# A change to a kernel

A Trainium2 kernel in raw Bass. Each change is traced through the code before it is run; then its result is given, and at the end why.

## The inputs

From the reference program:

~~~python
kernel_name = 'mk_xattn_ffn_d1_seqx_r4_71cc5c'
~~~

The reference program's inputs, by name, type and shape:

~~~text
x: float32 [4, 1024, 256]
ctx_768: float32 [4, 64, 192]
L0_xattn_Wq: float32 [256, 1024]
L0_xattn_Wk: float32 [192, 1024]
L0_xattn_Wv: float32 [192, 1024]
L0_xattn_Wo: float32 [1024, 256]
L0_xattn_bo: float32 [256]
L0_ffn_gate_w: float32 [8, 256]
L0_ffn_gate_b: float32 [8]
L0_ffn_w1: float32 [8, 256, 352]
L0_ffn_b1: float32 [8, 352]
L0_ffn_w3: float32 [8, 256, 352]
L0_ffn_b3: float32 [8, 352]
L0_ffn_w2: float32 [8, 352, 256]
L0_ffn_b2: float32 [8, 256]
L0_ffn_sw1: float32 [256, 352]
L0_ffn_sb1: float32 [352]
L0_ffn_sw3: float32 [256, 352]
L0_ffn_sb3: float32 [352]
L0_ffn_sw2: float32 [352, 256]
L0_ffn_sb2: float32 [256]
~~~

## The kernel

This version passes the check below. Parts that the changes do not touch are left out, as marked.

~~~python
from contextlib import ExitStack
import concourse.bass as bass
from concourse import mybir
F32 = mybir.dt.float32
F32R = mybir.dt.float32r
BF16 = mybir.dt.bfloat16
I32 = mybir.dt.int32
ALU = mybir.AluOpType
ACT = mybir.ActivationFunctionType
AX = mybir.AxisListType
P = 128
BANK = 512
PADS = P
LN_EPS = 1e-5
LOWEST = -3.0e38
def wait(eng, sem, n):
    if not isinstance(n, int) or n > 0:
        eng.wait_ge(sem, n)
def xattn_moe(nc, x, ctx, Wq, Wk, Wv, Wo, bo, gate_w, gate_b, w1, b1, w3, b3, w2, b2,
              sw1, sb1, sw3, sb3, sw2, sb2, out):
    B, N, D = x.shape
    _, NK, DC = ctx.shape
# ... lines 23 to 25 left out
    E, _, H = w1.shape
    E_DVE = E // 2
    TOP = 2
    T = B * N
    NT = T // P
    TPB = N // P
    KD = D // P
# ... lines 33 to 38 left out
    H3 = 3 * P
    KH = H3 // P
    HR = H - (KH - 1) * P
    NU = TOP * NT + E - 1
    assert HK == 2 * BANK and BK == 2 * P and D == 2 * P and NK == 64 and HR < P
    x_rows = x.rearrange("b n d -> (b n) d")
    xn2_dram = nc.dram_tensor("xn2_scratch", [T + PADS, D], F32, kind="Internal").ap()
    x2_dram = nc.dram_tensor("x2_scratch", [T, D], F32, kind="Internal").ap()
    slots_dram = nc.dram_tensor("slots_scratch", [P * NU, 2], I32, kind="Internal").ap()
    stack = ExitStack()
    with stack:
        def sb(name, shape, dt, on=stack):
            return on.enter_context(nc.sbuf_tensor(name, shape, dt))
        def sem(name):
            return stack.enter_context(nc.semaphore(name))
# ... lines 54 to 62 left out
        expert_of = sb("expert_of", [P, NU], I32)
        step_experts = sb("step_experts", [P, NU + 4], I32)
        slots = sb("slots", [P, NU, 2], I32)
        idx_in = sb("idx_in", [P, 2, 1], I32)
        idx_out = sb("idx_out", [P, 2, 1], I32)
        ws13h = sb("ws13h", [P, KD, 2 * H], F32R)
        ws2h = sb("ws2h", [P, KH, D], F32R)
        raw = ExitStack()
# ... lines 71 to 73 left out
        ws13l = sb("ws13l", [P, KD, 2 * H], F32R)
        ws2l = sb("ws2l", [P, KH, D], F32R)
        bs13 = sb("bs13", [P, 2 * H], F32)
# ... lines 77 to 82 left out
        raw = ExitStack()
# ... lines 84 to 105 left out
        raw = ExitStack()
# ... lines 107 to 134 left out
        w13h = sb("w13h", [P, E, KD, 2 * H], F32R)
        w2h = sb("w2h", [P, E, KH, D], F32R)
        raw = ExitStack()
        w2_raw = sb("w2_raw", [P, E, KH, D], F32, raw)
        w13_raw = sb("w13_raw", [P, E, KD, 2 * H], F32, raw)
        raw.close()
        w2l = sb("w2l", [P, E, KH, D], F32R)
# ... lines 142 to 149 left out
        chosen = sb("chosen", [P, NT, E], BF16, math)
# ... lines 151 to 154 left out
        w13l = sb("w13l", [P, E, KD, 2 * H], F32R)
        b13 = sb("b13", [P, E, 2 * H], F32)
        xrow = sb("xrow", [P, 2, D], F32)
        x2row = sb("x2row", [P, 2, D], F32)
        uxTh = sb("uxTh", [P, 2, D], F32R)
        uxTl = sb("uxTl", [P, 2, D], F32R)
        hid = sb("hid", [P, 2, H3], F32)
# ... lines 162 to 176 stand in the diff
            return ap.bitcast(F32)
        def sems(name):
            return [sem(name + "_even"), sem(name + "_odd")]
        def before(t):
            return 16 * (t // 2)
# ... lines 182 to 186 left out
        small_in = sem("small_in")
# ... lines 188 to 195 left out
        hid_one = sem("hid_one")
        pad2_zero = sem("pad2_zero")
# ... lines 198 to 214 left out
        xTh_ok = sem("xTh_ok")
        xTl_ok = sem("xTl_ok")
# ... lines 217 to 229 left out
        x2_ok = sem("x2_ok")
# ... lines 231 to 241 left out
        lg_ok = sem("lg_ok")
# ... lines 243 to 245 left out
        chosen_ok = sem("chosen_ok")
        rank_ok = sem("rank_ok")
        slot_ok = sem("slot_ok")
        eid_ok = sem("eid_ok")
        scat_out = sem("scat_out")
        slots_in = sem("slots_in")
# ... lines 252 to 255 left out
        raw_in = sem("raw_in")
        w_hi = sem("w_hi")
# ... lines 258 to 298 stand in the diff
        plan = [("C", 0, 0), ("C", 0, 1), ("W", 0, 0), ("K", 0, 0)]
        for j in range(NJ):
# ... lines 301 to 314 left out
        def s_bank(p):
            return (1, 6)[p]
# ... lines 317 to 323 stand in the diff
                    sp.dma_start(xin[:, (par + 1) % 2, :], x_rows[bass.ts(t, P), :]).then_inc(x_in[(par + 1) % 2], 16)
                t = s - 5
                if has(t, NT):
                    wait(sp, xn2_ok, t + 1)
                    sp.dma_start(xn2_dram[bass.ts(t, P), :], xn2[:, (par + 1) % 2, :]).then_inc(xn2_out[(par + 1) % 2], 16)
                t = s - 4
                if has(t, NT):
                    wait(sp, x2_ok, t + 1)
                    sp.dma_start(x2_dram[bass.ts(t, P), :], x2[:, par, :]).then_inc(x2_out[par], 16)
                t = s - 2
                if has(t, NT):
# ... lines 335 to 341 stand in the diff
            sp.dma_start(wq_sb[:, :, :], Wq.rearrange("(k p) n -> p k n", p=P)).then_inc(wq_in, 16)
            for i, (lo, n) in enumerate(KC):
                sp.dma_start(wv_raw[0:n, i, :], Wv[lo:lo + n, :]).then_inc(wv_in, 16)
            sp.dma_start(wo_raw[:, :, :], Wo.rearrange("(j p) d -> p j d", p=P)).then_inc(wo_in, 16)
            sp.dma_start(ws13[:, :, 0:H], sw1.rearrange("(k p) h -> p k h", p=P)).then_inc(sw_in, 16)
            sp.dma_start(ws13[:, :, H:2 * H], sw3.rearrange("(k p) h -> p k h", p=P)).then_inc(sw_in, 16)
            sp.wait_ge(raw2_zero, 1)
# ... lines 349 to 355 stand in the diff
            for half in xn2_out + x2_out:
                sp.wait_ge(half, before(NT))
# ... lines 358 to 392 stand in the diff
            pool.wait_ge(id_ok, 1)
            pool.affine_select(out=ident[:, :], in_=ident[:, :], compare_op=ALU.not_equal, fill=1.0, base=0,
                               pattern=[[-1, P]], channel_multiplier=1).then_inc(id_ok, 1)
            pool.memset(ws2[:, KH - 1, :], 0.0).then_inc(raw2_zero, 1)
# ... lines 397 to 399 left out
            pool.iota(record[:, :, :, 0], pattern=[[P, NT], [0, TOP]], base=0, channel_multiplier=1).then_inc(const_ok, 1)
            pool.memset(slots[:, :, 1], 0).then_inc(const_ok, 1)
# ... lines 402 to 408 stand in the diff
                    wait(pool, mv1_ok, t + 1)
                    wait(pool, nm1_ok, t - 1)
                    wait(pool, xn_ok, t - 1)
                    pool.tensor_tensor(rs1[:, p, 0:1], mv1[:, p, 1:2], eps[:, :], ALU.add).then_inc(eps1_ok, 1)
                    wait(pool, eps1_ok, t + 1)
                    pool.tensor_tensor(rs1[:, p, 1:2], rs1[:, p, 0:1], minus_half[:, :], ALU.pow).then_inc(rstd1_ok, 1)
                t = s - 5
                if has(t, NT):
                    p = (par + 1) % 2
                    wait(pool, mv2_ok, t + 1)
                    wait(pool, nm2_ok, t - 1)
                    wait(pool, xn2_ok, t - 1)
                    pool.tensor_tensor(rs2[:, p, 0:1], mv2[:, p, 1:2], eps[:, :], ALU.add).then_inc(eps2_ok, 1)
                    wait(pool, eps2_ok, t + 1)
                    pool.tensor_tensor(rs2[:, p, 1:2], rs2[:, p, 0:1], minus_half[:, :], ALU.pow).then_inc(rstd2_ok, 1)
                t = s - 2
                if has(t, NT):
                    p = par
                    wait(pool, inv_ok, t + 1)
                    heads = prob[:, p, :].rearrange("p (h k) -> p h k", k=NK)
                    pool.tensor_tensor(heads, heads, hinv[:, p, :].unsqueeze(2).to_broadcast([P, HEADS, NK]),
                                       ALU.mult).then_inc(norm_ok, 1)
                t = s - 3
                if has(t, NT):
# ... lines 433 to 439 stand in the diff
                    last = pool.tensor_tensor(low, raw, f32(high), ALU.subtract)
                last.then_inc(pre_w_lo, 1)
            pool.wait_ge(small_in, 96)
# ... lines 443 to 445 left out
            pool.memset(ones[:, :], 1.0).then_inc(const_ok, 1)
# ... lines 447 to 465 left out
            pool.memset(hid[:, :, H:H + 1], 1.0).then_inc(hid_one, 1)
            pool.dma_start(xn2_dram[T:T + PADS, :], yrow[:, 0, :]).then_inc(pads_out, 16)
            pool.dma_start(out[T:T + PADS, :], yrow[:, 0, :]).then_inc(pads_out, 16)
            pool.wait_ge(table_out, 16)
            pool.wait_ge(slot_ok, 1)
            for t in range(NT):
                for k in range(TOP):
                    pool.indirect_dma_start(slots_dram, bass.IndirectOffsetOnAxis(ap=slot[:, k, t:t + 1], axis=0),
                                            record[:, t, k, :], None).then_inc(scat_out, 16)
            with pool.Fori(E_DVE, E) as e:
                one = bass.ds(e, 1)
                wait(pool, w_hi, 3 * e + 3)
                for k in range(KD):
                    pool.tensor_tensor(w13l[:, one, k, :], w13_raw[:, one, k, :], f32(w13h[:, one, k, :]),
                                       ALU.subtract).then_inc(w_lo_pool, 1)
                flat = [a[:, one, :, :].rearrange("p e c d -> p (e c d)") for a in (w2l, w2_raw, w2h)]
# ... lines 482 to 512 stand in the diff
            act.dma_start(bo_bc[:, :], bo.rearrange("(a d) -> a d", a=1).to_broadcast([P, D])).then_inc(small_in, 16)
            act.dma_start(gateb_bc[:, :], gate_b.rearrange("(a d) -> a d", a=1).to_broadcast([P, E])).then_inc(small_in, 16)
            for k in range(KD):
                act.dma_start(gateT[:, k, :], gate_w[:, k * P:(k + 1) * P].rearrange("e p -> p e"),
# ... lines 517 to 523 stand in the diff
                    wait(act, T2_ok, t + 1)
                    wait(act, R_ok, t - 1)
                    act.activation(xn2T[:, p, :], ps[:, 0, 0:D], ACT.Copy).then_inc(xn2T_ok, 1)
                t = s - 5
                if has(t, NT):
# ... lines 529 to 532 left out
                    act.activation(xn2[:, p, :], x2[:, p, :], ACT.Identity, bias=nm2[:, p, :],
                                   scale=rs2[:, p, 1:2]).then_inc(xn2_ok, 1)
                t = s + 1
                if has(t, NT):
# ... lines 537 to 539 left out
                    act.activation(xn[:, p, :], xin[:, p, :], ACT.Identity, bias=nm1[:, p, :],
                                   scale=rs1[:, p, 1:2]).then_inc(xn_ok, 1)
# ... lines 542 to 555 left out
                if has(t, NT):
# ... lines 557 to 560 left out
                    for h in range(HS, HEADS):
                        act.activation(prob[:, p, h * NK:(h + 1) * NK], ps[:, s_bank(p) + h // 8, h % 8 * NK:(h % 8 + 1) * NK],
                                       ACT.Exp, bias=nmax[:, p, h - HS:h - HS + 1], scale=SCALE,
# ... lines 564 to 570 stand in the diff
            def high(kind, j):
# ... lines 572 to 611 left out
                    leave(c, Uh[:, 2 * i:2 * i + 2, j, :], bank.rearrange("p (b d) -> p b d", b=2)).then_inc(pre_act, 1)
# ... lines 613 to 670 stand in the diff
                    wait(dve, exp_ok, t + 1)
                    dve.tensor_reduce(hsum[:, p, 0:HS], heads(prob[:, p, 0:HS * NK]), AX.X, ALU.add).then_inc(sum_ok, 1)
# ... lines 673 to 730 left out
                if has(t, NT):
# ... lines 732 to 736 left out
                    dve.tensor_tensor(x2[:, p, :], ps[:, 5, 0:D], xres[:, p, :], ALU.add).then_inc(x2_ok, 1)
                    wait(dve, x2_ok, t + 1)
                    dve.bn_stats(st2[:, p, :], x2[:, p, :]).then_inc(st2_ok, 1)
                    wait(dve, st2_ok, t + 1)
                    wait(dve, rstd2_ok, t - 1)
# ... lines 742 to 748 stand in the diff
            for v in (vTh, vTl):
# ... lines 750 to 752 left out
            for c, (kind, j, i) in enumerate(plan):
# ... lines 754 to 775 left out
                else:
                    last = dve.tensor_tensor(Ul[:, 2 * i:2 * i + 2, j, :], bank.rearrange("p (b d) -> p b d", b=2),
                                             f32(Uh[:, 2 * i:2 * i + 2, j, :]), ALU.subtract)
# ... lines 779 to 790 stand in the diff
                ins.then_inc(rt, 1)
                dve.wait_ge(rt, linked[0])
            def over_e(ap):
                return ap.unsqueeze(2).to_broadcast([P, NT, E])
            dve.wait_ge(lg_ok, NT)
# ... lines 796 to 805 left out
            for k, mark in enumerate((first, second)):
# ... lines 807 to 812 left out
                if k == 0:
                    link(dve.scalar_tensor_tensor(out=biased[:, :, :], in0=mark[:, :, :], scalar=LOWEST,
                                                  in1=biased[:, :, :], op0=ALU.mult, op1=ALU.add))
            dve.tensor_tensor(chosen[:, :, :], first[:, :, :], second[:, :, :], ALU.add).then_inc(chosen_ok, 1)
# ... lines 817 to 828 stand in the diff
            link(dve.tensor_reduce(tiles, mA[:, :, :].rearrange("p t e -> p (t e)").rearrange("p (e t) -> p e t", e=E),
                                   AX.X, ALU.add))
            ee = mB[:, 0:E, :]
            link(dve.tensor_tensor(ee, upto[:, :, :], tiles.unsqueeze(1).to_broadcast([P, E, E]), ALU.mult))
# ... lines 833 to 839 stand in the diff
                link(dve.tensor_reduce(v32[:, 5 + k, :], mA[:, :, :], AX.X, ALU.add))
            link(dve.tensor_copy(slot[:, :, :], v32[:, 5:5 + TOP, :]))
            link(dve.tensor_scalar(slot_col[:, :, :], slot[:, :, :], 7, None, ALU.logical_shift_right))
# ... lines 843 to 848 stand in the diff
            link(dve.tensor_reduce(passed, big[:, :, :], AX.X, ALU.add))
            link(dve.tensor_scalar(expert_of[:, :], passed, float(E - 1), None, ALU.min))
            link(dve.memset(step_experts[:, :], 0))
# ... lines 852 to 907 stand in the diff
            def product(out, stationary, moving, n):
# ... lines 909 to 946 left out
                last.then_inc(pre_pe, 1)
# ... lines 948 to 954 stand in the diff
                                   lambda k, part: (xTh, xTl)[part][:, p, k * P:(k + 1) * P],
# ... lines 956 to 958 left out
                if has(t, NT):
                    wait(pe, xTl_ok, t + 1)
# ... lines 961 to 1003 left out
                if has(t, NT):
                    p = (par + 1) % 2
                    wait(pe, xn2_ok, t + 1)
                    wait(pe, lg_ok, t)
                    wait(pe, xTl_ok, s + 1 if has(s, NT) else NT)
                    for k in range(KD):
# ... lines 1010 to 1079 stand in the diff
def kernel(**inputs):
    import numpy as _np
# ... lines 1082 to 1095 left out
~~~

## The check

Each version is built for the chip and then run in the instruction-level simulator with its race detector on. The run must end, and the outputs must be finite and agree with the reference within bounds. A version can fail by a data race, a semaphore race, a deadlock, NaN or inf, wrong values, a read of memory that it has not written, or a refusal by the build. The simulator fills memory that was never written with NaN and refuses most reads of bytes that still belong to an earlier tile.

## Change 1, to the kernel above

~~~diff
--- before.py
+++ after.py
@@ -162,15 +162,13 @@
         hTh = sb("hTh", [P, H3], F32R)
         hTl = sb("hTl", [P, H3], F32R)
         yrow = sb("yrow", [P, 2, D], F32)
-        early = ExitStack()
-        logits = sb("logits", [P, NT, E], F32, early)
-        tri = sb("tri", [P, P], BF16, early)
-        ones = sb("ones", [P, P], BF16, early)
-        pref = sb("pref", [P, E], F32, early)
-        upto = sb("upto", [P, E, E], F32, early)
-        tile128 = sb("tile128", [P, NT], F32, early)
-        unit_no = sb("unit_no", [P, NU], F32, early)
-        early.close()
+        logits = sb("logits", [P, NT, E], F32)
+        tri = sb("tri", [P, P], BF16)
+        ones = sb("ones", [P, P], BF16)
+        pref = sb("pref", [P, E], F32)
+        upto = sb("upto", [P, E, E], F32)
+        tile128 = sb("tile128", [P, NT], F32)
+        unit_no = sb("unit_no", [P, NU], F32)
         uv = sb("uv", [P, 2, H], F32)
         ps = stack.enter_context(nc.psum_tensor("ps", [P, 8, BANK], F32))
         def f32(ap):
@@ -258,41 +256,62 @@
         w_lo = sem("w_lo")
         w_lo_pool = sem("w_lo_pool")
         b13_in = sem("b13_in")
-        class Unit:
-            def __init__(self, name):
-                self.row_in = sems(name + "_row_in")
-                self.X_ok = sem(name + "_X_ok")
-                self.xTh_ok = sem(name + "_xTh_ok")
-                self.xTl_ok = sem(name + "_xTl_ok")
-                self.UV_ok = sem(name + "_UV_ok")
-                self.bias_ok = sem(name + "_bias_ok")
-                self.z_ok = sem(name + "_z_ok")
-                self.h_ok = sem(name + "_h_ok")
-                self.H_ok = sem(name + "_H_ok")
-                self.hTh_ok = sem(name + "_hTh_ok")
-                self.hTl_ok = sem(name + "_hTl_ok")
-                self.Y_ok = sem(name + "_Y_ok")
-                self.y_ok = sem(name + "_y_ok")
-                self.y_out = sems(name + "_y_out")
-                self.x2_in = sems(name + "_x2_in")
-        sh = Unit("shared")
-        ro = Unit("routed")
-        def steps(eng, n, lead, lag, body, extra=0, skip=0, begun=None, per=2):
+        row_in = sems("row_in")
+        X_ok = sem("X_ok")
+        uxTh_ok = sem("uxTh_ok")
+        uxTl_ok = sem("uxTl_ok")
+        UV_ok = sem("UV_ok")
+        bias_ok = sem("bias_ok")
+        z_ok = sem("z_ok")
+        h_ok = sem("h_ok")
+        H_ok = sem("H_ok")
+        hTh_ok = sem("hTh_ok")
+        hTl_ok = sem("hTl_ok")
+        Y_ok = sem("Y_ok")
+        x2row_in = sems("x2row_in")
+        sum_row_ok = sem("sum_row_ok")
+        y_ok = sem("y_ok")
+        y_out = sems("y_out")
+        NALL = NT + NU
+        def steps(eng, n, lead, lag, body, begun=None, per=2):
             s0 = (lag + 2) // 2 * 2
             s1 = s0 + (n - lead - s0) // per * per
             for s in range(-lead if begun is None else begun, s0):
+                body(s, s % 2)
+            loop(eng, s0, s1, body, per)
+            for s in range(s1, n + lag):
+                body(s, s % 2)
+        def loop(eng, start, end, body, per):
+            with eng.Fori(0, (end - start) // per) as k:
+                for i in range(per):
+                    body(per * k + (start + i), i % 2)
+        def expert_steps(eng, body, begun=0, per=4, weights=(0, 0), weight=None):
+            s0, lag = 6, 4
+            w0 = s0 + weights[0]
+            w1 = w0 + 2 * weights[1]
+            s1 = w1 + (NT - w1) // per * per
+            r0 = NT + lag + 2
+            r1 = r0 + (NALL - r0) // per * per
+            def shared(s, par):
+                body(s, par, False)
+            for s in range(begun, s0):
                 body(s, s % 2, None)
-            def loop(start, end, numbered=False):
-                with eng.Fori(0, (end - start) // per) as k:
+            if weights[0]:
+                loop(eng, s0, w0, shared, per)
+            if weights[1]:
+                with eng.Fori(0, (w1 - w0) // per) as k:
                     for i in range(per):
-                        body(per * k + (start + i), i % 2, per // 2 * k + i // 2 if numbered and i % 2 else None)
-            if skip:
-                loop(s0, s0 + 2 * skip)
-            if extra:
-                loop(s0 + 2 * skip, s0 + 2 * (skip + extra), True)
-            loop(s0 + 2 * (skip + extra), s1)
-            for s in range(s1, n + lag):
+                        shared(per * k + (w0 + i), i % 2)
+                        if i % 2:
+                            weight(per // 2 * k + i // 2)
+            loop(eng, w1, s1, shared, per)
+            for s in range(s1, r0):
                 body(s, s % 2, None)
+            loop(eng, r0, r1, lambda s, par: body(s, par, True), per)
+            for s in range(r1, NALL + lag):
+                body(s, s % 2, True)
+        def is_routed(t, routed):
+            return t >= NT if routed is None else routed
         def has(t, n):
             return not isinstance(t, int) or 0 <= t < n
         halves = [(slice(0, DH), 0), (slice(DH, P), 1)]
@@ -317,7 +336,7 @@
         block = stack.enter_context(nc.Block())
         @block.sync
         def _(sp):
-            def tile_step(s, par, _):
+            def tile_step(s, par):
                 t = s + 3
                 if has(t, NT):
                     wait(sp, xn_ok, t - 1)
@@ -335,7 +354,7 @@
                     wait(sp, x2_ok, t - 1)
                     sp.dma_start(xres[:, par, :], x_rows[bass.ts(t, P), :]).then_inc(xres_in[par], 16)
             for s in (-3, -2):
-                tile_step(s, s % 2, None)
+                tile_step(s, s % 2)
             sp.dma_start(ctx_sb[:, :, :], ctx.rearrange("b s c -> (b s) c").rearrange("(r p) c -> p r c", p=P)).then_inc(ctx_in, 16)
             for i, (lo, n) in enumerate(KC):
                 sp.dma_start(wk_raw[0:n, i, :], Wk[lo:lo + n, :]).then_inc(wk_in, 16)
@@ -349,7 +368,7 @@
             sp.dma_start(ws2[:, 0:KH - 1, :], sw2[0:(KH - 1) * P, :].rearrange("(c p) d -> p c d", p=P)).then_inc(sw_in, 16)
             sp.dma_start(ws2[0:HR, KH - 1, :], sw2[(KH - 1) * P:H, :]).then_inc(sw_in, 16)
             sp.dma_start(ws2[HR:HR + 1, KH - 1, :], sb2.rearrange("(a d) -> a d", a=1)).then_inc(sw_in, 16)
-            tile_step(-1, 1, None)
+            tile_step(-1, 1)
             sp.wait_ge(pre_pe, NPRE)
             sp.wait_ge(pre_dve, NPRE)
             steps(sp, NT, 3, 5, tile_step, begun=0, per=6)
@@ -358,35 +377,47 @@
             sp.wait_ge(O_ok, NT)
             sp.wait_ge(lg_ok, NT)
             sp.wait_ge(x2_ok, NT)
-            sp.dma_start(b13[:, :, 0:H], b1.rearrange("(a e) h -> a e h", a=1).to_broadcast([P, E, H])).then_inc(b13_in, 16)
-            sp.dma_start(b13[:, :, H:2 * H], b3.rearrange("(a e) h -> a e h", a=1).to_broadcast([P, E, H])).then_inc(b13_in, 16)
-            def shared_step(s, par, e):
+            def shared_step(s, par):
                 t = s + 2
                 if has(t, NT):
-                    wait(sp, sh.X_ok, t - 1)
-                    sp.dma_start(xrow[:, par, :], xn2_dram[bass.ts(t, P), :]).then_inc(sh.row_in[par], 16)
+                    wait(sp, X_ok, t - 1)
+                    sp.dma_start(xrow[:, par, :], xn2_dram[bass.ts(t, P), :]).then_inc(row_in[par], 16)
                 t = s - 4
                 if has(t, NT):
-                    wait(sp, sh.y_ok, t + 1)
-                    sp.dma_start(out[bass.ts(t, P), :], yrow[:, par, :]).then_inc(sh.y_out[par], 16)
+                    wait(sp, sum_row_ok, t + 1)
+                    sp.dma_start(out[bass.ts(t, P), :], yrow[:, par, :]).then_inc(y_out[par], 16)
                 t = s - 2
                 if has(t, NT):
-                    wait(sp, sh.y_ok, t - 1)
-                    sp.dma_start(x2row[:, par, :], x2_dram[bass.ts(t, P), :]).then_inc(sh.x2_in[par], 16)
-                if e is not None:
-                    one = bass.ds(e, 1)
-                    sp.dma_start(w13_raw[:, one, :, 0:H], w1[one, :, :].rearrange("e (k p) h -> p e k h", p=P)).then_inc(raw_in, 16)
-                    sp.dma_start(w13_raw[:, one, :, H:2 * H], w3[one, :, :].rearrange("e (k p) h -> p e k h", p=P)).then_inc(raw_in, 16)
-                    sp.dma_start(w2_raw[:, one, 0:KH - 1, :], w2[one, 0:(KH - 1) * P, :].rearrange("e (c p) d -> p e c d", p=P)).then_inc(raw_in, 16)
-                    sp.dma_start(w2_raw[0:HR, one, KH - 1, :], w2[one, (KH - 1) * P:H, :].rearrange("e p d -> p e d")).then_inc(raw_in, 16)
-                    sp.dma_start(w2_raw[HR:HR + 1, one, KH - 1, :], b2[one, :].rearrange("e (a d) -> a e d", a=1)).then_inc(raw_in, 16)
-            sp.wait_ge(eid_ok, 1)
-            sp.wait_ge(pad2_zero, 1)
-            steps(sp, NT, 2, 4, shared_step, extra=E, per=4)
+                    wait(sp, sum_row_ok, t - 1)
+                    sp.dma_start(x2row[:, par, :], x2_dram[bass.ts(t, P), :]).then_inc(x2row_in[par], 16)
+            def weight(e):
+                sp.wait_ge(eid_ok, 1)
+                sp.wait_ge(pad2_zero, 1)
+                one = bass.ds(e, 1)
+                sp.dma_start(w13_raw[:, one, :, 0:H], w1[one, :, :].rearrange("e (k p) h -> p e k h", p=P)).then_inc(raw_in, 16)
+                sp.dma_start(w13_raw[:, one, :, H:2 * H], w3[one, :, :].rearrange("e (k p) h -> p e k h", p=P)).then_inc(raw_in, 16)
+                sp.dma_start(w2_raw[:, one, 0:KH - 1, :], w2[one, 0:(KH - 1) * P, :].rearrange("e (c p) d -> p e c d", p=P)).then_inc(raw_in, 16)
+                sp.dma_start(w2_raw[0:HR, one, KH - 1, :], w2[one, (KH - 1) * P:H, :].rearrange("e p d -> p e d")).then_inc(raw_in, 16)
+                sp.dma_start(w2_raw[HR:HR + 1, one, KH - 1, :], b2[one, :].rearrange("e (a d) -> a e d", a=1)).then_inc(raw_in, 16)
+                for i, b in enumerate((b1, b3)):
+                    sp.dma_start(b13[:, one, i * H:(i + 1) * H],
+                                 b[one, :].rearrange("(a e) h -> a e h", a=1).to_broadcast([P, 1, H])).then_inc(b13_in, 16)
+            for s in range(-2, 6):
+                shared_step(s, s % 2)
+            with sp.Fori(0, E // 2) as k:
+                for i in range(4):
+                    shared_step(4 * k + (6 + i), i % 2)
+                    if i % 2:
+                        weight(2 * k + i // 2)
+            w1_end = 6 + 2 * E
+            s1 = w1_end + (NT - 2 - w1_end) // 4 * 4
+            loop(sp, w1_end, s1, shared_step, 4)
+            for s in range(s1, NT + 4):
+                shared_step(s, s % 2)
             sp.wait_ge(scat_out, 16 * TOP * NT)
             sp.dma_start(slots[:, :, :], slots_dram.rearrange("(p n) c -> p n c", p=P)).then_inc(slots_in, 16)
-            sp.wait_ge(ro.y_out[0], before(NU + 1))
-            sp.wait_ge(ro.y_out[1], before(NU))
+            sp.wait_ge(y_out[0], before(NALL + 1))
+            sp.wait_ge(y_out[1], before(NALL))
         @block.gpsimd
         def _(pool):
             pool.memset(ident[:, :], 0.0).then_inc(id_ok, 1)
@@ -402,7 +433,7 @@
             pool.iota(slots[:, :, 0], pattern=[[0, NU]], base=T, channel_multiplier=1).then_inc(const_ok, 1)
             pool.wait_ge(const_ok, 5)
             pool.dma_start(slots_dram.rearrange("(p n) c -> p n c", p=P), slots[:, :, :]).then_inc(table_out, 16)
-            def tile_step(s, par, _):
+            def tile_step(s, par):
                 t = s + 1
                 if has(t, NT):
                     p = (par + 1) % 2
@@ -433,7 +464,7 @@
                     p = (par + 1) % 2
                     wait(pool, xres_in[p], before(t) + 16)
                     pool.tensor_tensor(xres[:, p, :], xres[:, p, :], bo_bc[:, :], ALU.add).then_inc(xb_ok, 1)
-            tile_step(-1, 1, None)
+            tile_step(-1, 1)
             for c, (kind, j) in enumerate(w_plan):
                 pool.wait_ge(pre_w_hi, c + 1)
                 for low, raw, high in zip(*(w_pieces(kind, j, name) for name in ("low", "raw", "high"))):
@@ -482,31 +513,30 @@
                 pool.tensor_tensor(flat[0], flat[1], f32(flat[2]), ALU.subtract).then_inc(w_lo_pool, 1)
             pool.wait_ge(pads_out, 32)
             pool.wait_ge(slots_in, 16)
-            pool.wait_ge(sh.X_ok, NT)
-            def routed_step(s, par, _):
+            def routed_step(s, par):
                 t = s - 4
                 if has(t, NU):
                     p = par
                     if isinstance(t, int) and t == 0:
-                        for half in sh.y_out:
+                        for half in y_out:
                             pool.wait_ge(half, before(NT))
-                    wait(pool, ro.y_out[1 - p], before(t + 1))
+                    wait(pool, y_out[1 - p], before(NT + t + 1))
                     pool.tensor_copy(idx_out[:, p, :], slots[:, bass.ds(t, 1), 0]).then_inc(idx_out_ok, 1)
                     wait(pool, idx_out_ok, t + 1)
-                    wait(pool, ro.y_ok, t + 1)
+                    wait(pool, y_ok, t + 1)
                     pool.sem_inc(waited_pool, 1)
                     pool.indirect_dma_start(out, bass.IndirectOffsetOnAxis(ap=idx_out[:, p, :], axis=0),
-                                            yrow[:, p, :], None, compute_op=ALU.add).then_inc(ro.y_out[p], 16)
+                                            yrow[:, p, :], None, compute_op=ALU.add).then_inc(y_out[p], 16)
                 t = s + 2
                 if has(t, NU):
                     p = par
-                    wait(pool, ro.row_in[p], before(t))
+                    wait(pool, row_in[p], before(NT + t))
                     pool.tensor_copy(idx_in[:, p, :], slots[:, bass.ds(t, 1), 0]).then_inc(idx_in_ok, 1)
                     wait(pool, idx_in_ok, t + 1)
-                    wait(pool, ro.X_ok, t - 1)
+                    wait(pool, X_ok, NT + t - 1)
                     pool.sem_inc(waited_pool, 1)
                     pool.indirect_dma_start(xrow[:, p, :], None, xn2_dram,
-                                            bass.IndirectOffsetOnAxis(ap=idx_in[:, p, :], axis=0)).then_inc(ro.row_in[p], 16)
+                                            bass.IndirectOffsetOnAxis(ap=idx_in[:, p, :], axis=0)).then_inc(row_in[p], 16)
             steps(pool, NU, 2, 4, routed_step, per=4)
         @block.scalar
         def _(act):
@@ -517,7 +547,7 @@
                               allow_slow_non_contiguous=True).then_inc(small_in, 16)
             act.dma_start(bs13[:, 0:H], sb1.rearrange("(a d) -> a d", a=1).to_broadcast([P, H])).then_inc(small_in, 16)
             act.dma_start(bs13[:, H:2 * H], sb3.rearrange("(a d) -> a d", a=1).to_broadcast([P, H])).then_inc(small_in, 16)
-            def tile_step(s, par, _):
+            def tile_step(s, par):
                 t = s - 6
                 if has(t, NT):
                     p = par
@@ -564,7 +594,7 @@
                                        accum_out=hsum[:, p, h:h + 1])
                     wait(act, sub_ok, t + 1)
                     act.activation(prob[:, p, 0:HS * NK], prob[:, p, 0:HS * NK], ACT.Exp, scale=SCALE).then_inc(exp_ok, 1)
-            tile_step(-1, 1, None)
+            tile_step(-1, 1)
             def leave(c, out, in_):
                 act.wait_ge(pre_pe, c + 1)
                 return act.activation(out, in_, ACT.Copy)
@@ -613,58 +643,54 @@
             act.wait_ge(pre_pe, NPRE)
             act.wait_ge(pre_dve, NPRE)
             act.wait_ge(small_in, 96)
-            tile_step(0, 0, None)
+            tile_step(0, 0)
             act.wait_ge(sw_in, 80)
             act.activation(ws13h[:, :, :], ws13[:, :, :], ACT.Copy).then_inc(sw_hi, 1)
             act.activation(ws2h[:, :, :], ws2[:, :, :], ACT.Copy).then_inc(sw_hi, 1)
             steps(act, NT, 1, 6, tile_step, begun=1, per=6)
             act.wait_ge(rt_sub, 1)
             act.activation(score[:, :, :], mA[:, :, :], ACT.Exp).then_inc(rt_exp, 1)
-            def unit_step(u, n, s, par, routed):
+            def unit_step(s, par, routed):
                 t = s - 4
-                if has(t, n) and routed:
-                    p = par
-                    if isinstance(t, int) and t == 0:
+                if has(t, NALL) and is_routed(t, routed):
+                    p = par
+                    if isinstance(t, int) and t == NT:
                         act.wait_ge(slots_in, 16)
-                        for half in sh.y_out:
-                            act.wait_ge(half, before(NT))
-                    wait(act, u.Y_ok, t + 1)
-                    wait(act, u.y_out[p], before(t))
+                    wait(act, Y_ok, t + 1)
+                    wait(act, y_out[p], before(t))
                     act.activation(yrow[:, p, :], ps[:, 6 + p, 0:D], ACT.Copy,
-                                   scale=slots[:, bass.ds(t, 1), 1].bitcast(F32)).then_inc(u.y_ok, 1)
+                                   scale=slots[:, bass.ds(t - NT, 1), 1].bitcast(F32)).then_inc(y_ok, 1)
                 t = s
-                if has(t, n):
-                    p = par
-                    wait(act, u.X_ok, t + 1)
-                    wait(act, u.UV_ok, t - 1)
-                    act.activation(uxTh[:, p, :], ps[:, 0, 0:D], ACT.Copy).then_inc(u.xTh_ok, 1)
+                if has(t, NALL):
+                    p = par
+                    wait(act, X_ok, t + 1)
+                    wait(act, UV_ok, t - 1)
+                    act.activation(uxTh[:, p, :], ps[:, 0, 0:D], ACT.Copy).then_inc(uxTh_ok, 1)
                 t = s - 3
-                if has(t, n):
-                    wait(act, u.H_ok, t + 1)
-                    wait(act, u.Y_ok, t)
-                    act.activation(hTh[:, :], ps[:, 5, 0:H3], ACT.Copy).then_inc(u.hTh_ok, 1)
+                if has(t, NALL):
+                    wait(act, H_ok, t + 1)
+                    wait(act, Y_ok, t)
+                    act.activation(hTh[:, :], ps[:, 5, 0:H3], ACT.Copy).then_inc(hTh_ok, 1)
                 t = s - 2
-                if has(t, n):
-                    p = par
-                    wait(act, u.z_ok, t + 1)
-                    act.activation(hid[:, p, 0:H], hid[:, p, 0:H], ACT.Silu).then_inc(u.h_ok, 1)
-            def shared_step(s, par, e):
-                unit_step(sh, NT, s, par, False)
-                if e is not None:
-                    wait(act, raw_in, 80 * e + 80)
-                    for k in range(KD):
-                        act.activation(w13h[:, bass.ds(e, 1), k, :], w13_raw[:, bass.ds(e, 1), k, :], ACT.Copy).then_inc(w_hi, 1)
-                    high, raw = [a[:, bass.ds(e, 1), :, :].rearrange("p e c d -> p (e c d)") for a in (w2h, w2_raw)]
-                    act.activation(high, raw, ACT.Copy).then_inc(w_hi, 1)
+                if has(t, NALL):
+                    p = par
+                    wait(act, z_ok, t + 1)
+                    act.activation(hid[:, p, 0:H], hid[:, p, 0:H], ACT.Silu).then_inc(h_ok, 1)
+            def weight(e):
+                one = bass.ds(e, 1)
+                wait(act, raw_in, 80 * e + 80)
+                for k in range(KD):
+                    act.activation(w13h[:, one, k, :], w13_raw[:, one, k, :], ACT.Copy).then_inc(w_hi, 1)
+                high, raw = [a[:, one, :, :].rearrange("p e c d -> p (e c d)") for a in (w2h, w2_raw)]
+                act.activation(high, raw, ACT.Copy).then_inc(w_hi, 1)
             act.wait_ge(lg_ok, NT)
             act.wait_ge(hid_one, 3)
-            steps(act, NT, 0, 4, shared_step, extra=E, skip=2, per=4)
-            steps(act, NU, 0, 4, lambda s, par, _: unit_step(ro, NU, s, par, True), per=4)
+            expert_steps(act, unit_step, weights=(4, E), weight=weight)
         @block.vector
         def _(dve):
             def heads(ap):
                 return ap.rearrange("p (h k) -> p h k", k=NK)
-            def tile_step(s, par, _):
+            def tile_step(s, par):
                 t = s - 2
                 if has(t, NT):
                     p = par
@@ -742,7 +768,7 @@
                     dve.sem_inc(waited_dve, 1)
                     dve.bn_aggr(mv2[:, p, :], st2[:, p, :]).then_inc(mv2_ok, 1)
             for s in (-2, -1):
-                tile_step(s, s % 2, None)
+                tile_step(s, s % 2)
             dve.wait_ge(zeros_ok, 1)
             for k in (kTh, kTl):
                 dve.tensor_copy(k[:, :, :, :].rearrange("p a r n -> p (a r n)"), zeros[:, :]).then_inc(kT_zero, 1)
@@ -779,12 +805,56 @@
                 last.then_inc(pre_dve, 1)
             dve.wait_ge(pre_pe, NPRE)
             dve.wait_ge(pre_act, NPRE)
-            tile_step(0, 0, None)
+            tile_step(0, 0)
             dve.wait_ge(sw_hi, 1)
             dve.tensor_tensor(ws13l[:, :, :], ws13[:, :, :], f32(ws13h[:, :, :]), ALU.subtract).then_inc(sw_lo, 1)
             dve.wait_ge(sw_hi, 2)
             dve.tensor_tensor(ws2l[:, :, :], ws2[:, :, :], f32(ws2h[:, :, :]), ALU.subtract).then_inc(sw_lo, 1)
             steps(dve, NT, 2, 6, tile_step, begun=1, per=6)
+            def unit_step(s, par, routed):
+                t = s - 4
+                if has(t, NALL) and not is_routed(t, routed):
+                    p = par
+                    wait(dve, Y_ok, t + 1)
+                    wait(dve, x2row_in[p], before(t) + 16)
+                    wait(dve, y_out[p], before(t))
+                    dve.tensor_tensor(yrow[:, p, :], ps[:, 6 + p, 0:D], x2row[:, p, :], ALU.add).then_inc(sum_row_ok, 1)
+                t = s
+                if has(t, NALL):
+                    p = par
+                    wait(dve, uxTh_ok, t + 1)
+                    wait(dve, UV_ok, t - 1)
+                    dve.tensor_tensor(uxTl[:, p, :], ps[:, 0, 0:D], f32(uxTh[:, p, :]), ALU.subtract).then_inc(uxTl_ok, 1)
+                t = s - 3
+                if has(t, NALL):
+                    wait(dve, hTh_ok, t + 1)
+                    wait(dve, Y_ok, t)
+                    dve.tensor_tensor(hTl[:, :], ps[:, 5, 0:H3], f32(hTh[:, :]), ALU.subtract).then_inc(hTl_ok, 1)
+                t = s - 1
+                if has(t, NALL):
+                    p = (par + 1) % 2
+                    if is_routed(t, routed):
+                        e = dve.value_load(expert_of[0:1, bass.ds(t - NT, 1)], min_val=0, max_val=E - 1)
+                        if isinstance(t, int) and t == NT:
+                            dve.wait_ge(b13_in, 32 * E)
+                        bias = b13[:, bass.ds(e, 1), :].rearrange("p e (a h) -> p (e a) h", a=2)
+                    else:
+                        bias = bs13[:, :].rearrange("p (a h) -> p a h", a=2)
+                    wait(dve, UV_ok, t + 1)
+                    wait(dve, z_ok, t)
+                    dve.tensor_tensor(uv[:, :, :], ps[:, 1 + 2 * p:3 + 2 * p, 0:H], bias, ALU.add).then_inc(bias_ok, 1)
+                    wait(dve, bias_ok, t + 1)
+                    wait(dve, H_ok, t - 1)
+                    dve.tensor_tensor(hid[:, p, 0:H], uv[:, 0, :], uv[:, 1, :], ALU.mult).then_inc(z_ok, 1)
+            def weight(e):
+                one = bass.ds(e, 1)
+                for k in range(KD):
+                    wait(dve, w_hi, 3 * e + k + 1)
+                    dve.tensor_tensor(w13l[:, one, k, :], w13_raw[:, one, k, :], f32(w13h[:, one, k, :]),
+                                      ALU.subtract).then_inc(w_lo, 1)
+                wait(dve, w_hi, 3 * e + 3)
+                low, raw, high = [a[:, one, :, :].rearrange("p e c d -> p (e c d)") for a in (w2l, w2_raw, w2h)]
+                dve.tensor_tensor(low, raw, f32(high), ALU.subtract).then_inc(w_lo, 1)
             linked = [0]
             def link(ins):
                 linked[0] += 1
@@ -817,12 +887,14 @@
             for k, mark in enumerate((first, second)):
                 link(dve.tensor_tensor(mA[:, :, :], mark[:, :, :], score[:, :, :], ALU.mult))
                 link(dve.tensor_reduce(record[:, :, k, 1].bitcast(F32), mA[:, :, :], AX.X, ALU.add))
+            dve.wait_ge(small_in, 96)
+            unit_step(0, 0, None)
             dve.wait_ge(rank_ok, 2)
             rows = v32[:, 4, 0:E]
             tiles = v32[:, 4, E:2 * E]
             ends = v32[:, 4, 2 * E:3 * E]
             begin = v32[:, 4, 3 * E:4 * E]
-            link(dve.tensor_reduce(rows, ps[:, 1, 0:NT * E].rearrange("p (t e) -> p e t", e=E), AX.X, ALU.add))
+            link(dve.tensor_reduce(rows, ps[:, 7, 0:NT * E].rearrange("p (t e) -> p e t", e=E), AX.X, ALU.add))
             link(dve.tensor_tensor(mA[:, :, :].rearrange("p t e -> p (t e)").rearrange("p (e t) -> p e t", e=E),
                                    rows.unsqueeze(2).to_broadcast([P, E, NT]),
                                    tile128[:, :].unsqueeze(1).to_broadcast([P, E, NT]), ALU.is_gt))
@@ -833,7 +905,7 @@
             link(dve.tensor_reduce(ends, ee, AX.X, ALU.add))
             link(dve.tensor_tensor(begin, ends, tiles, ALU.subtract))
             link(dve.scalar_tensor_tensor(out=slot8[:, :, :], in0=begin.unsqueeze(1).to_broadcast([P, NT, E]),
-                                          scalar=float(P), in1=ps[:, 0, 0:NT * E].rearrange("p (t e) -> p t e", e=E),
+                                          scalar=float(P), in1=ps[:, 6, 0:NT * E].rearrange("p (t e) -> p t e", e=E),
                                           op0=ALU.mult, op1=ALU.add))
             for k, mark in enumerate((first, second)):
                 link(dve.tensor_tensor(mA[:, :, :], mark[:, :, :], slot8[:, :, :], ALU.mult))
@@ -843,6 +915,8 @@
             link(dve.tensor_scalar(slot_row[:, :, :], slot[:, :, :], P - 1, None, ALU.bitwise_and))
             dve.scalar_tensor_tensor(out=slot[:, :, :], in0=slot_row[:, :, :], scalar=float(NU), in1=slot_col[:, :, :],
                                      op0=ALU.mult, op1=ALU.add).then_inc(slot_ok, 1)
+            dve.wait_ge(hid_one, 3)
+            unit_step(1, 1, None)
             link(dve.tensor_tensor(big[:, :, :], unit_no[:, :].unsqueeze(2).to_broadcast([P, NU, E]),
                                    ends.unsqueeze(1).to_broadcast([P, NU, E]), ALU.is_ge))
             passed = mB[:, :, :].rearrange("p t e -> p (t e)")[:, 0:NU]
@@ -852,56 +926,9 @@
             link(dve.tensor_copy(step_experts[:, 1:1 + NU], expert_of[:, :]))
             dve.scalar_tensor_tensor(out=step_experts[:, 4:4 + NU], in0=expert_of[:, :], scalar=float(E),
                                      in1=step_experts[:, 4:4 + NU], op0=ALU.mult, op1=ALU.add).then_inc(eid_ok, 1)
-            def unit_step(u, n, s, par, routed):
-                t = s - 4
-                if has(t, n) and not routed:
-                    p = par
-                    wait(dve, u.Y_ok, t + 1)
-                    wait(dve, u.x2_in[p], before(t) + 16)
-                    wait(dve, u.y_out[p], before(t))
-                    dve.tensor_tensor(yrow[:, p, :], ps[:, 6 + p, 0:D], x2row[:, p, :], ALU.add).then_inc(u.y_ok, 1)
-                t = s
-                if has(t, n):
-                    p = par
-                    wait(dve, u.xTh_ok, t + 1)
-                    wait(dve, u.UV_ok, t - 1)
-                    dve.tensor_tensor(uxTl[:, p, :], ps[:, 0, 0:D], f32(uxTh[:, p, :]), ALU.subtract).then_inc(u.xTl_ok, 1)
-                t = s - 3
-                if has(t, n):
-                    wait(dve, u.hTh_ok, t + 1)
-                    wait(dve, u.Y_ok, t)
-                    dve.tensor_tensor(hTl[:, :], ps[:, 5, 0:H3], f32(hTh[:, :]), ALU.subtract).then_inc(u.hTl_ok, 1)
-                t = s - 1
-                if has(t, n):
-                    p = (par + 1) % 2
-                    if routed:
-                        e = dve.value_load(expert_of[0:1, bass.ds(t, 1)], min_val=0, max_val=E - 1)
-                        bias = b13[:, bass.ds(e, 1), :].rearrange("p e (a h) -> p (e a) h", a=2)
-                    else:
-                        bias = bs13[:, :].rearrange("p (a h) -> p a h", a=2)
-                    wait(dve, u.UV_ok, t + 1)
-                    wait(dve, u.z_ok, t)
-                    dve.tensor_tensor(uv[:, :, :], ps[:, 1 + 2 * p:3 + 2 * p, 0:H], bias, ALU.add).then_inc(u.bias_ok, 1)
-                    wait(dve, u.bias_ok, t + 1)
-                    wait(dve, u.H_ok, t - 1)
-                    dve.tensor_tensor(hid[:, p, 0:H], uv[:, 0, :], uv[:, 1, :], ALU.mult).then_inc(u.z_ok, 1)
-            def shared_step(s, par, e):
-                unit_step(sh, NT, s, par, False)
-                if e is not None:
-                    for k in range(KD):
-                        wait(dve, w_hi, 3 * e + k + 1)
-                        dve.tensor_tensor(w13l[:, bass.ds(e, 1), k, :], w13_raw[:, bass.ds(e, 1), k, :],
-                                          f32(w13h[:, bass.ds(e, 1), k, :]), ALU.subtract).then_inc(w_lo, 1)
-                    wait(dve, w_hi, 3 * e + 3)
-                    flat = [a[:, bass.ds(e, 1), :, :].rearrange("p e c d -> p (e c d)") for a in (w2l, w2_raw, w2h)]
-                    dve.tensor_tensor(flat[0], flat[1], f32(flat[2]),
-                                      ALU.subtract).then_inc(w_lo, 1)
+            unit_step(2, 0, None)
             dve.wait_ge(pads_out, 32)
-            dve.wait_ge(hid_one, 3)
-            dve.wait_ge(small_in, 96)
-            steps(dve, NT, 0, 4, shared_step, extra=E_DVE, skip=2, per=4)
-            dve.wait_ge(b13_in, 32)
-            steps(dve, NU, 0, 4, lambda s, par, _: unit_step(ro, NU, s, par, True), per=4)
+            expert_steps(dve, unit_step, begun=3, weights=(4, E_DVE), weight=weight)
         @block.tensor
         def _(pe):
             PARTS = ((0, 0), (1, 0), (0, 1))
@@ -948,7 +975,7 @@
             pe.wait_ge(pre_act, NPRE)
             pe.wait_ge(pre_dve, NPRE)
             pe.wait_ge(small_in, 96)
-            def tile_step(s, par, _):
+            def tile_step(s, par):
                 def scores(t, p, g):
                     b = t // TPB
                     return product(ps[:, s_bank(p) + g, :],
@@ -1010,70 +1037,75 @@
                         last = pe.transpose(ps[:, 0, k * P:(k + 1) * P], xn2[:, p, k * P:(k + 1) * P], ident[:, :])
                     last.then_inc(T2_ok, 1)
             steps(pe, NT, 0, 6, tile_step, per=6)
-            pe.wait_ge(chosen_ok, 1)
-            pe.wait_ge(x2_ok, NT)
-            pe.wait_ge(lg_ok, NT)
-            flat = chosen[:, :, :].rearrange("p t e -> p (t e)")
-            pe.matmul(ps[:, 1, 0:NT * E], ones[:, :], flat, start=True, stop=True).then_inc(rank_ok, 1)
-            pe.matmul(ps[:, 0, 0:NT * E], tri[:, :], flat, start=True, stop=False, skip_group_check=True)
-            for t in range(NT - 1):
-                n = NT - 1 - t
-                last = pe.matmul(ps[:, 0, (t + 1) * E:NT * E], ones[:, :],
-                                 chosen[:, t:t + 1, :].to_broadcast([P, n, E]), start=False, stop=(t == NT - 2),
-                                 skip_group_check=True)
-            last.then_inc(rank_ok, 1)
-            pe.wait_ge(slot_ok, 1)
-            def unit_step(u, n, s, par, routed):
+            def unit_step(s, par, routed):
                 def weights(parts, e, k, part, cols):
-                    if not routed:
+                    if e is None:
                         return parts[part][:, k, cols]
                     return parts[part][:, bass.ds(e, 1), k, cols].rearrange("p a n -> p (a n)")
                 e_uv = e_y = None
-                if routed:
-                    both = pe.value_load(step_experts[0:1, bass.ds(s, 1)], min_val=0, max_val=E * E - 1)
-                    e_uv, e_y = both % E, both // E
+                if is_routed(s - 1, routed):
+                    if isinstance(s, int) and s - 1 == NT:
+                        pe.wait_ge(eid_ok, 1)
+                        pe.wait_ge(w_lo, 3 * E_DVE)
+                        pe.wait_ge(w_lo_pool, 3 * (E - E_DVE))
+                    both = pe.value_load(step_experts[0:1, bass.ds(s - NT, 1)], min_val=0, max_val=E * E - 1)
+                    e_uv = both % E
+                    if is_routed(s - 4, routed):
+                        e_y = both // E
                 t = s - 4
-                if has(t, n):
-                    p = par
-                    wait(pe, u.hTl_ok, t + 1)
-                    wait(pe, u.y_ok, t - 1)
-                    w2s = (w2h, w2l) if routed else (ws2h, ws2l)
+                if has(t, NALL):
+                    p = par
+                    wait(pe, hTl_ok, t + 1)
+                    if is_routed(t - 2, routed):
+                        wait(pe, y_ok, t - 1 - NT)
+                    else:
+                        wait(pe, sum_row_ok, t - 1)
+                    w2s = (w2h, w2l) if is_routed(t, routed) else (ws2h, ws2l)
                     product(ps[:, 6 + p, 0:D],
                             lambda k, part: (hTh, hTl)[part][:, k * P:(k + 1) * P],
-                            lambda k, part: weights(w2s, e_y, k, part, slice(0, D)), KH).then_inc(u.Y_ok, 1)
+                            lambda k, part: weights(w2s, e_y, k, part, slice(0, D)), KH).then_inc(Y_ok, 1)
                 t = s
-                if has(t, n):
-                    p = par
-                    wait(pe, u.row_in[p], before(t) + 16)
-                    wait(pe, u.xTl_ok, t)
+                if has(t, NALL):
+                    p = par
+                    wait(pe, row_in[p], before(t) + 16)
+                    wait(pe, uxTl_ok, t)
                     for k in range(KD):
                         last = pe.transpose(ps[:, 0, k * P:(k + 1) * P], xrow[:, p, k * P:(k + 1) * P], ident[:, :])
-                    last.then_inc(u.X_ok, 1)
+                    last.then_inc(X_ok, 1)
                 t = s - 3
-                if has(t, n):
-                    p = (par + 1) % 2
-                    wait(pe, u.h_ok, t + 1)
-                    wait(pe, u.hTl_ok, t)
+                if has(t, NALL):
+                    p = (par + 1) % 2
+                    wait(pe, h_ok, t + 1)
+                    wait(pe, hTl_ok, t)
                     for k in range(KH):
                         last = pe.transpose(ps[:, 5, k * P:(k + 1) * P], hid[:, p, k * P:(k + 1) * P], ident[:, :])
-                    last.then_inc(u.H_ok, 1)
+                    last.then_inc(H_ok, 1)
                 t = s - 1
-                if has(t, n):
-                    p = (par + 1) % 2
-                    wait(pe, u.xTl_ok, t + 1)
-                    wait(pe, u.bias_ok, t - 1)
-                    w13 = (w13h, w13l) if routed else (ws13h, ws13l)
+                if has(t, NALL):
+                    p = (par + 1) % 2
+                    wait(pe, uxTl_ok, t + 1)
+                    wait(pe, bias_ok, t - 1)
+                    w13 = (w13h, w13l) if is_routed(t, routed) else (ws13h, ws13l)
                     for g in range(2):
                         last = product(ps[:, 1 + 2 * p + g, 0:H],
                                        lambda k, part: (uxTh, uxTl)[part][:, p, k * P:(k + 1) * P],
                                        lambda k, part: weights(w13, e_uv, k, part, slice(g * H, (g + 1) * H)), KD)
-                    last.then_inc(u.UV_ok, 1)
+                    last.then_inc(UV_ok, 1)
+            pe.wait_ge(x2_ok, NT)
+            pe.wait_ge(lg_ok, NT)
+            unit_step(0, 0, None)
+            pe.wait_ge(chosen_ok, 1)
+            flat = chosen[:, :, :].rearrange("p t e -> p (t e)")
+            pe.matmul(ps[:, 7, 0:NT * E], ones[:, :], flat, start=True, stop=True).then_inc(rank_ok, 1)
+            pe.matmul(ps[:, 6, 0:NT * E], tri[:, :], flat, start=True, stop=False, skip_group_check=True)
+            for t in range(NT - 1):
+                n = NT - 1 - t
+                last = pe.matmul(ps[:, 6, (t + 1) * E:NT * E], ones[:, :],
+                                 chosen[:, t:t + 1, :].to_broadcast([P, n, E]), start=False, stop=(t == NT - 2),
+                                 skip_group_check=True)
+            last.then_inc(rank_ok, 1)
             pe.wait_ge(sw_lo, 2)
-            steps(pe, NT, 0, 4, lambda s, par, _: unit_step(sh, NT, s, par, False), per=4)
-            pe.wait_ge(w_lo, 3 * E_DVE)
-            pe.wait_ge(w_lo_pool, 3 * (E - E_DVE))
-            pe.wait_ge(eid_ok, 1)
-            steps(pe, NU, 0, 4, lambda s, par, _: unit_step(ro, NU, s, par, True), per=4)
+            expert_steps(pe, unit_step, begun=1)
 _INS = ['x', 'ctx_768', 'L0_xattn_Wq', 'L0_xattn_Wk', 'L0_xattn_Wv', 'L0_xattn_Wo', 'L0_xattn_bo',
         'L0_ffn_gate_w', 'L0_ffn_gate_b', 'L0_ffn_w1', 'L0_ffn_b1', 'L0_ffn_w3', 'L0_ffn_b3', 'L0_ffn_w2', 'L0_ffn_b2',
         'L0_ffn_sw1', 'L0_ffn_sb1', 'L0_ffn_sw3', 'L0_ffn_sb3', 'L0_ffn_sw2', 'L0_ffn_sb2']
~~~

### Trace

1. The diff, in order.
   - SBUF: `logits`, `tri`, `ones`, `pref`, `upto`, `tile128`, `unit_no` leave the closed `early` stack, so `uv` no longer overlays them.
   - Semaphores: the two `Unit` sets become one set, plus `sum_row_ok`; `NALL = NT + NU`. `steps` loses its extras; `loop`, `expert_steps` and `is_routed` are new.
   - SP: `b13` is loaded per expert, `eid_ok` and `pad2_zero` waits move into `weight`, and the shared loop is written out. The `slots` load stays after that loop.
   - Pool: gathers and scatters use global counts on `row_in`, `y_out`, `X_ok`.
   - ACT, DVE, PE: one pipeline over NALL tiles. Rank matmuls move from PSUM banks 1 and 0 to 7 and 6. `unit_step(0..2)` is woven into the DVE routing chain.

2. SBUF. Does un-aliasing matter or overflow? `unit_step(1)` writes `uv` before `unit_no` is read for `big`, so separate bytes are required and are now given. Growth is one small group of tables; the total cannot be formed because many allocations are left out.

3. Banks 6 and 7. PE used to wait `slot_ok` after the rank matmuls, and that wait is gone. Could Y(0) overwrite bank 6 before DVE reads ranks? PE's Y(0) waits `hTl_ok` 1. DVE makes that at step 3, in `expert_steps(dve, unit_step, begun=3, ...)`, after the linked read `in1=ps[:, 6, 0:NT * E]`. `link` waits for each read to finish. Bank 7 is read still earlier. Closed by `wait(pe, hTl_ok, t + 1)`.

4. First trips.
   - SP at s=-2 loads xrow(0), giving `row_in[0]`=16. PE `unit_step(0)` transposes to bank 0, `X_ok`=1. ACT writes `uxTh`, DVE waits `uxTh_ok` 1 and makes `uxTl_ok`=1. ACT first needs `hid_one` 3. The printed Pool increments come before `wait_ge(slot_ok, 1)`; the lines just above them are left out.
   - PE step 1 waits `row_in[1]` 16 and `uxTl_ok` 1, then makes UV(0). DVE `unit_step(1)` waits `UV_ok` 1 and writes `uv` and `hid` after `hid_one` 3.
   - `weight` first runs on SP at s=7, where `eid_ok` is needed. SP at s=7 already needs `sum_row_ok` 4, from DVE step 7, which is past the routing chain. No cycle here.

5. `b13`. Each expert adds 2 DMAs × 16 = 32, so DVE's `b13_in, 32 * E` at `t == NT` is the full total. The source `b[one, :]` becomes [1,1,H] broadcast to [P,1,H], and the destination is [P,1,H]. The shapes agree.

6. Weights. `raw_in` is waited as 80e+80 with five DMAs per expert; the next expert's could be in flight, and the Trainium skill's DMA page warns that early completions of a later DMA can fill such a count. SP still starts experts at step 6 and ACT still consumes from step 10, as in the removed loops, and the new `eid_ok` wait only delays SP. The change adds no overlap here, though the warning itself stands for silicon.

7. Indices at the seam. PE at s=NT+1 loads `step_experts[1]`, whose low part is the expert of routed tile 0. At s=NT+4 the high part gives the expert for Y. The last s, NALL+3, reads index NU+3 of NU+4. In bounds. `y_ok` at t=NT+2 is waited to 1 and `sum_row_ok` at t=NT+1 to NT; both match the evacuation of tile t-2.

8. Counts shared by SP and Pool. Pool's gather t=0 waits `row_in[0]` ≥ before(NT) = 8NT, which is all even SP loads, and `X_ok` ≥ NT-1, so xrow[0] is free. PE's value for tile NT is before(NT)+16 = 8NT+16. These values are consistent, provided the gather is ever issued.

9. When is the gather of routed tile 0 issued? Pool runs `pool.wait_ge(slots_in, 16)` before `steps(pool, NU, 2, 4, routed_step, per=4)`. The only printed increment is SP's `sp.dma_start(slots[:, :, :], ...).then_inc(slots_in, 16)`. That stands after `for s in range(s1, NT + 4): shared_step(s, s % 2)`. So SP must finish step NT+3 first, which waits `sum_row_ok` NT.

10. Can `sum_row_ok` reach NT without the gather? Take the tail by steps.
    - PE step NT: Y(NT-4) waits `hTl_ok` NT-3 and runs. Then t=NT passes `has(t, NALL)`, so `wait(pe, row_in[p], before(t) + 16)` asks for 8NT+16 on `row_in[0]`. SP issues only tiles below NT: `if has(t, NT)` in the static part, and the loop ends at s1-1 with t = s1+1 ≤ NT-1. SP therefore supplies 8NT. The missing 16 can come only from Pool's gather.
    - DVE step NT: sums tile NT-4, so `sum_row_ok` = NT-3. It then waits `uxTh_ok` NT+1, which ACT cannot give without `X_ok` NT+1.
    - SP step NT: t=NT-4 waits `sum_row_ok` NT-3, passes. SP step NT+1: t=NT-3 waits `sum_row_ok` NT-2. That needs `Y_ok` NT-2, made by PE at step NT+1, which lies behind the blocked transpose of step NT.

11. The ring is: PE step NT waits for Pool's gather; Pool waits `slots_in`; SP's slot load waits behind shared step NT+1; that waits `sum_row_ok` NT-2; DVE waits `Y_ok` NT-2; PE is stopped at step NT. Could another queue break it? ACT only waits on `slots_in`, at step NT+4. Before the change, the shared pipeline drained by itself through step NT+3, since `has(t, n)` with n=NT made X(NT) vanish; the merged pipeline has no such drain. No timing avoids this ring.

12. Remaining places. Pool's scatter t=0 waits both `y_out` halves to 8NT, so the SP stores land before the adds. SP's final waits, before(NALL+1) and before(NALL), match the even and odd counts. These hold but lie beyond the ring.

13. Weighing. The slot load behind the last shared stores, set against a PE pipeline that needs routed rows from step NT on, stops four engines and then Pool on every schedule. The unformed SBUF total and the unseen Pool lines are only possible troubles. The forecast is a deadlock near the seam, after most shared tiles have been computed.

Verdict before the run: it deadlocks (chance of passing: 4 in 100).

### Result

The version deadlocked.

~~~text
DeadlockException: Deadlock detected!
simulate(): machine quiescent with 5 timeline(s) still parked — deadlock:
  Core 0: PE waits for PL, PL waits for SP, SP waits for DVE, DVE waits for ACT, ACT waits for PE.
  The program has branches, so an instruction said to be still to come may never run.
  Core 0: PE is stuck at I-7697 (EventSemaphore, just before kernel.py:1073): row_in_even (Sem183) is 256 and must be >= 272. PL I-1400 (DMACopy, kernel.py:538) would add 16, but comes 4 instructions after I-1393, where PL is stuck; 7 more instructions would add to it.
  Core 0: PL is stuck at I-1393 (EventSemaphore, just before kernel.py:534): slots_in (Sem173) is 0 and must be >= 16. SP I-760 (DMACopy, kernel.py:418) would add 16, but comes 4 instructions after I-752, where SP is stuck.
  Core 0: SP is stuck at I-752 (DMACopy, kernel.py:388): sum_row_ok (Sem198) is 29 and must be >= 30. DVE I-5003 (TensorTensor, kernel.py:821) would add 1, but comes 9 instructions after I-4989, where DVE is stuck; 2 more instructions would add to it.
  Core 0: DVE is stuck at I-4989 (EventSemaphore, just before kernel.py:827): uxTh_ok (Sem186) is 32 and must be >= 33. ACT I-2998 (Activation, kernel.py:668) would add 1, but comes 1 instruction after I-2997, where ACT is stuck; 10 more instructions would add to it.
  Core 0: ACT is stuck at I-2997 (EventSemaphore, just before kernel.py:668): X_ok (Sem185) is 32 and must be >= 33. PE I-7699 (Matmult, kernel.py:1073) would add 1, but comes 2 instructions after I-7697, where PE is stuck; 10 more instructions would add to it.
~~~

## Trying a fix

Step 11 found this ring. PE's missing 16 on row_in_even (256 of 272) is Pool's gather; Pool stands at slots_in 0, and SP at sum_row_ok 29 of 30, before its slots load. DVE and ACT, at uxTh_ok and X_ok 32 of 33, complete it.

~~~diff
--- before.py
+++ after.py
@@ -413,8 +413,8 @@
             s1 = w1_end + (NT - 2 - w1_end) // 4 * 4
             loop(sp, w1_end, s1, shared_step, 4)
+            sp.wait_ge(scat_out, 16 * TOP * NT)
+            sp.dma_start(slots[:, :, :], slots_dram.rearrange("(p n) c -> p n c", p=P)).then_inc(slots_in, 16)
             for s in range(s1, NT + 4):
                 shared_step(s, s % 2)
-            sp.wait_ge(scat_out, 16 * TOP * NT)
-            sp.dma_start(slots[:, :, :], slots_dram.rearrange("(p n) c -> p n c", p=P)).then_inc(slots_in, 16)
             sp.wait_ge(y_out[0], before(NALL + 1))
             sp.wait_ge(y_out[1], before(NALL))
~~~

The slots load now precedes SP's static tail, whose first step is at most NT-2. Its scat_out wait needs only Pool's scatters, which follow table_out and slot_ok, and neither needs that tail. Pool can then gather tiles 0 and 1 after X_ok reaches NT-1 and NT, while SP drains its stores. No space is added. The remaining risk is a fault in the routed part, which the deadlock hid; the seam counts recount consistently. Chance of passing: 86 in 100.

The patched version stopped with an error in the simulator.

~~~text
RuntimeError: Attempt to update semaphore #183 row_in_even in software dma but it must start at 0 and instead its value is 256
~~~

### A second try, on top of the first

The first deadlock is gone and a fault it hid now shows: Pool has passed slots_in and reached its first gather. SP has raised row_in_even to 16 × 16 = 256 with the 16 even tiles of NT = 32. The change merged the Unit sets, so Pool's software DMA then adds to that same semaphore. The Trainium skill's DMA page requires a semaphore to be 0 at its first DMA use, and the simulator enforces this for software DMA. y_out has the same slip: SP's stores leave each half at 256 before Pool's first scatter. Pool therefore needs its own pair for gathers and another for scatters, counted from zero. PE, ACT, Pool and SP's last waits must follow them, while ACT and Pool still wait for SP's stores at the seam.

~~~diff
--- before.py
+++ after.py
@@ -273,4 +273,6 @@
         y_ok = sem("y_ok")
         y_out = sems("y_out")
+        routed_row_in = sems("routed_row_in")
+        routed_y_out = sems("routed_y_out")
         NALL = NT + NU
         def steps(eng, n, lead, lag, body, begun=None, per=2):
@@ -417,6 +419,6 @@
             for s in range(s1, NT + 4):
                 shared_step(s, s % 2)
-            sp.wait_ge(y_out[0], before(NALL + 1))
-            sp.wait_ge(y_out[1], before(NALL))
+            sp.wait_ge(routed_y_out[0], before(NU + 1))
+            sp.wait_ge(routed_y_out[1], before(NU))
         @block.gpsimd
         def _(pool):
@@ -521,5 +523,5 @@
                         for half in y_out:
                             pool.wait_ge(half, before(NT))
-                    wait(pool, y_out[1 - p], before(NT + t + 1))
+                    wait(pool, routed_y_out[1 - p], before(t + 1))
                     pool.tensor_copy(idx_out[:, p, :], slots[:, bass.ds(t, 1), 0]).then_inc(idx_out_ok, 1)
                     wait(pool, idx_out_ok, t + 1)
@@ -527,9 +529,9 @@
                     pool.sem_inc(waited_pool, 1)
                     pool.indirect_dma_start(out, bass.IndirectOffsetOnAxis(ap=idx_out[:, p, :], axis=0),
-                                            yrow[:, p, :], None, compute_op=ALU.add).then_inc(y_out[p], 16)
+                                            yrow[:, p, :], None, compute_op=ALU.add).then_inc(routed_y_out[p], 16)
                 t = s + 2
                 if has(t, NU):
                     p = par
-                    wait(pool, row_in[p], before(NT + t))
+                    wait(pool, routed_row_in[p], before(t))
                     pool.tensor_copy(idx_in[:, p, :], slots[:, bass.ds(t, 1), 0]).then_inc(idx_in_ok, 1)
                     wait(pool, idx_in_ok, t + 1)
@@ -537,5 +539,5 @@
                     pool.sem_inc(waited_pool, 1)
                     pool.indirect_dma_start(xrow[:, p, :], None, xn2_dram,
-                                            bass.IndirectOffsetOnAxis(ap=idx_in[:, p, :], axis=0)).then_inc(row_in[p], 16)
+                                            bass.IndirectOffsetOnAxis(ap=idx_in[:, p, :], axis=0)).then_inc(routed_row_in[p], 16)
             steps(pool, NU, 2, 4, routed_step, per=4)
         @block.scalar
@@ -657,6 +659,8 @@
                     if isinstance(t, int) and t == NT:
                         act.wait_ge(slots_in, 16)
+                        for half in y_out:
+                            act.wait_ge(half, before(NT))
                     wait(act, Y_ok, t + 1)
-                    wait(act, y_out[p], before(t))
+                    wait(act, routed_y_out[p], before(t - NT))
                     act.activation(yrow[:, p, :], ps[:, 6 + p, 0:D], ACT.Copy,
                                    scale=slots[:, bass.ds(t - NT, 1), 1].bitcast(F32)).then_inc(y_ok, 1)
@@ -1068,5 +1072,8 @@
                 if has(t, NALL):
                     p = par
-                    wait(pe, row_in[p], before(t) + 16)
+                    if is_routed(t, routed):
+                        wait(pe, routed_row_in[p], before(t - NT) + 16)
+                    else:
+                        wait(pe, row_in[p], before(t) + 16)
                     wait(pe, uxTl_ok, t)
                     for k in range(KD):
~~~

Both new pairs start at zero and only Pool increments them, so gathers and scatters meet the rule. NT is even, so parity survives subtracting NT. X_ok still orders each gather after the last use of its xrow half, and SP's stores finish before ACT overwrites yrow or Pool scatters. Four semaphores are added, fewer than the removed second set held. An unreached fault in the routed tiles is the main remaining risk. Chance of passing: 87 in 100.

The patched version passed the check.

The run confirms both repairs together on this input; the patched version was not run on a chip. The patch cures the ring and keeps the merged pipeline, but gives up one running count on `row_in` and `y_out`. SP's tail stores now also queue behind `scat_out`. No run tested the `y_out` half alone. The first try's "the seam counts recount consistently" holds for values only: `row_in` could not serve Pool's software DMA at all.

## Why change 1 failed

The code decides the deadlock: a queue holds back what follows a wait. Before the change, the shared pipeline with n = NT ended without a routed row, so all its sums drained and SP reached the slot load.

The second fault follows from the rule that a semaphore must be 0 at its first software DMA use. Before the change the two `Unit` sets kept SP's and Pool's DMA counts apart.

A chip would hang in the ring as well, since the cycle lies in the program's own waits and holds whatever the timing.

The trace in hindsight. Steps 9 to 11 decided it.

Step 6 is false in its details. "SP still starts experts at step 6": `weight` runs at odd `i`, so first after step 7, as step 4 had it. "ACT still consumes from step 10": w0 is 10, but the first expert follows step 11. "The new `eid_ok` wait": it is the old wait, moved from before the shared loop into `weight`, so it does not add a delay to SP.

Steps 8 and 12 recounted the totals on `row_in` and `y_out` and found them consistent, but did not ask whether SP's DMAs and Pool's software DMAs may share a semaphore. The second run showed for `row_in` that they may not.

The patched version leaves the `raw_in` count that step 6 doubts as it was; the runs settle nothing about it on silicon. Step 4 rested partly on left-out Pool lines, and step 2 formed no total; the run got past the build. The first try's claim that Pool's scatters need nothing from SP's tail also rested on left-out Pool lines; the second run, in which Pool passed `slots_in`, bore it out.

To carry over. When two pipelines are merged into one, check whether a load that feeds the second part is still issued behind work that the merged loop can finish only after that load. Follow the ring of waits with real counts at the seam. When their semaphores are merged too, check which engine's DMAs add to each, and that it is 0 when the first software DMA uses it.
